# A change to a kernel

A Trainium2 kernel in raw Bass. Each change is traced through the code before it is run; then its result is given, and at the end why.

## The inputs

From the reference program:

~~~python
kernel_name = 'mk_adaln_d1_jaxref_r8_f7d8bc'
~~~

The reference program's inputs, by name, type and shape:

~~~text
L0_attn_x: float32 [16, 512, 128]
L0_attn_Win: float32 [128, 256]
L0_attn_bin_: float32 [256]
L0_attn_Bp: float32 [256, 16]
L0_attn_Cp: float32 [16, 256]
L0_attn_Dp: float32 [256]
L0_attn_Wout: float32 [256, 128]
L0_attn_bout: float32 [128]
L0_ffn_Wr: float32 [128, 8]
L0_ffn_br: float32 [8]
L0_ffn_W1: float32 [8, 128, 512]
L0_ffn_b1: float32 [8, 512]
L0_ffn_g1: float32 [8, 512]
L0_ffn_be1: float32 [8, 512]
L0_ffn_W2: float32 [8, 512, 128]
L0_ffn_b2: float32 [8, 128]
L0_ffn_g2: float32 [8, 128]
L0_ffn_be2: float32 [8, 128]
L0_c: float32 [16, 128]
L0_wmod: float32 [128, 768]
~~~

## The kernel

This version passes the check below. Parts that the changes do not touch are left out, as marked.

~~~python
from contextlib import ExitStack
import concourse.bass as bass
from concourse import mybir
def adaln_ssm_moe_kernel(nc, x_in, win_in, bin_in, bp_in, cp_in, dp_in, wout_in, bout_in, wr_in, br_in,
                         w1_in, b1_in, g1_in, be1_in, w2_in, b2_in, g2_in, be2_in, c_in, wmod_in, out):
    F32, F32R, BF16 = mybir.dt.float32, mybir.dt.float32r, mybir.dt.bfloat16
    I32, U32 = mybir.dt.int32, mybir.dt.uint32
    ALU = mybir.AluOpType
    ACT = mybir.ActivationFunctionType
    AX = mybir.AxisListType.X
    B, L, D = x_in.shape
    P = 128
    J = L // P
    T = B * L
# ... lines 15 to 17 left out
    E, _, F = w1_in.shape
    CF = F // P
    TOPK = 2
    EPS = 1e-5
    DECAY = 0.9
    REGION = T + P
    EXPERT_TILES = TOPK * NT + E - 1
    SPARE = E * REGION
# ... lines 26 to 28 left out
    ROUND1_BATCHES = 4
    GROUP_ENDS = (ROUND1_BATCHES, 7, 10, 13, 14, 15, 16)
    ROUND1 = (ROUND1_BATCHES * J * TOPK * P - E * (P - 1)) // P
    ROUND2 = EXPERT_TILES - ROUND1
    assert ROUND1 % 8 == 0 and GROUP_ENDS[-1] == B and max(ROUND1, ROUND2) <= P
    assert D == P and B % 8 == 0 and E * CF == 4 * J * TOPK
# ... lines 35 to 42 left out
    with ExitStack() as ctx:
# ... lines 44 to 47 left out
        bank = [ctx.enter_context(nc.psum_tensor(f"bank{n}", [P, 512], F32)) for n in range(8)]
        X = sb("X", [P, NT, D])
# ... lines 50 to 52 left out
        SLOTS = 8
        shifts = sb("shifts", [P, SLOTS, 3 * D])
# ... lines 55 to 95 left out
        onesf = sb("onesf", [P, P])
        offs = sb("offs", [P, P], I32)
        ident = sb("ident", [P, P])
        before = sb("before", [P, P], BF16)
# ... lines 100 to 104 left out
        iota_ei = sb("iota_ei", [P, E], I32)
        base_e = sb("base_e", [P, E])
        token_i = sb("token_i", [P, NT], I32)
# ... lines 108 to 117 left out
        assert L == F
# ... lines 119 to 127 left out
        ve12, sq12, hv12, rs12, nm12 = [sb(f"{name}_12", [P, 2, J]) for name in ("ve", "sq", "hv", "rs", "nm")]
# ... lines 129 to 140 left out
        slot = [sb(f"slot_{k}", [P, J, TOPK], I32) for k in range(RING)]
        GROUPS = len(GROUP_ENDS)
        EE = GROUPS * E
        cnt = sb("cnt", [P, EE])
        cnt_i = sb("cnt_i", [P, GROUPS, E], I32)
        nt_i = sb("nt_i", [P, EE], I32)
        nt_f = sb("nt_f", [P, EE])
        ends = sb("ends", [P, EE])
        ones_e = sb("ones_e", [P, EE])
        jump = sb("jump", [P, EE])
        step_of = sb("step_of", [P, EE])
        begin_row = sb("begin_row", [P, EE + 1])
        W1E = 2
        w1_raw = [shifts_flat[:, q * W1E * F:(q + 1) * W1E * F].rearrange("p (e f) -> p e f", e=W1E) for q in range(2)]
        own_tile = sb("own_tile", [P, 1])
        own_e = sb("own_e", [P, 1])
        own_hop = sb("own_hop", [P, 1])
        own_row = sb("own_row", [P, 1])
        past = sb("past", [P, EE])
        hop = sb("hop", [P, EE])
        full = sb("full", [P, E + EE])
        own_turn = sb("own_turn", [P, 1])
        spread = sb("spread", [P, 2, P])
        tile_e = sb("tile_e", [P, EXPERT_TILES])
        experts = sb("experts", [P, EXPERT_TILES], I32)
        tile_row = sb("tile_row", [P, EXPERT_TILES], I32)
        hrow = [sb(f"hrow_{n}", [P, ROW])[:] for n in range(SLOTS)]
# ... lines 168 to 183 left out
        target = [sb(f"target_{n}", [P, 1], I32) for n in range(TARGETS)]
# ... lines 185 to 200 left out
        assert all(tiles_for(b) + 11 <= piece_tile(b, 0) for b in range(EARLY))
# ... lines 202 to 205 left out
        shift_rows = [shifts[:, n, :] for n in range(SLOTS)]
        shift_rows += [of[:, n * 3 * D:(n + 1) * 3 * D] for of in (xi_flat[1], mix_flat) for n in range(2)]
        shift_rows += [scan[0][:, 0:3 * D], scan[1][:, 0:3 * D], spare_gb[0][:, 0:3 * D], spare_gb[1][:, 0:3 * D].bitcast(F32)]
        def ring(i):
            return i % (2 * SLOTS) if i < WIDE_UNTIL else i % SLOTS
# ... lines 211 to 227 left out
        assert EARLY == 11 and LAST == 15 and GROUP_ENDS[-2] == LAST
# ... lines 229 to 236 left out
        shifts_loaded = [sem(f"pair_of_shifts_loaded{n}") for n in range(SLOTS)]
# ... lines 238 to 247 left out
        (x1_ready, n2_ready, t2_done, h2T_ready, back_done, logit_done, rows_ready, logit_ready, best_ready,
         besti_ready, hot_ready, hots_ready, carry_ready, rank_done, placed_ready, slot_ready,
         ids_ready) = [sem(n) for n in (
             "x1_ready", "n2_ready", "t2_done", "h2T_ready", "back_done", "logit_done", "rows_ready", "logit_ready",
             "best_ready", "besti_ready", "hot_ready", "hots_ready", "carry_ready", "rank_done",
             "placed_ready", "slot_ready", "ids_ready")]
# ... lines 254 to 260 left out
        count_done, counts_ready, table_step, spread_ready, spread_done, table_ready, padding_stored = (
            sem("count_done"), sem("counts_ready"), sem("table_step"), sem("spread_ready"), sem("spread_done"),
            sem("table_ready"), sem("padding_stored"))
        hrow_loaded = [sem(f"hrow_loaded{n}") for n in range(SLOTS)]
        (t3_done, h3hi_ready, h3lo_ready, h_done, r_ready, tr_done, rT_ready, y_done, stf_ready, v0_ready, v_ready, sty_ready,
         vg_ready, vs_ready, y_ready, target_ready) = [sem(n) for n in (
             "t3_done", "h3hi_ready", "h3lo_ready", "h_done", "r_ready", "tr_done", "rT_ready", "y_done", "stf_ready", "v0_ready",
# ... lines 268 to 272 left out
        late_gb_ready, late_total_done, late_out_ready, last_sum_ready, last_gb_ready, last_out_ready = (
            sem("late_gb_ready"), sem("late_total_done"), sem("late_out_ready"), sem("last_sum_ready"), sem("last_gb_ready"), sem("last_out_ready"))
        out_stored = sem("out_stored")
        lead_ready, half_gate_ready, gates_ready, last_y_ready = sem("lead_ready"), sem("half_gate_ready"), sem("gates_ready"), sem("last_y_ready")
        early_loaded = [sem(f"early_loaded{q}") for q in range(2)]
        early_y0g_ready, early_sum_ready, early_gb_ready, early_out_ready = (
            sem("early_y0g_ready"), sem("early_sum_ready"), sem("early_gb_ready"), sem("early_out_ready"))
        block = ctx.enter_context(nc.Block())
        PER = 16 * J * TOPK
        def on(i, n):
            return not isinstance(i, int) or 0 <= i < n
# ... lines 284 to 289 stand in the diff
        assert B % RING == 0 and E == B // 2
        def stored(b, k):
            return (b - k) * (PER // RING)
        def norms(s):
            return slice(0 if on(s - 1, EXPERT_TILES) else 1, 2 if on(s - 4, EXPERT_TILES) else 1)
        def run(step, first):
            for s in range(first, LAST1 + 1):
                step(s, s % 2, s // 2, s % RING)
        def run_tiles(step):
            for s in range(FIRST2, LAST2 + 1):
                step(s, s % TURN)
# ... lines 301 to 305 left out
        def _(sp):
# ... lines 307 to 318 left out
            sp.dma_start(br[:], br_in.rearrange("(o e) -> o e", o=1).broadcast_to([P, E])).then_inc(small_loaded, 16)
# ... lines 320 to 348 left out
            sp.dma_start(means[:, 0:E, :], sums_d[1:2].broadcast_to([P, E, D])).then_inc(sums_loaded, 16)
# ... lines 350 to 364 left out
            sp.wait_ge(table_ready, 1)
            starts = [sp.value_load(tile_row[0:1, n:n + 1], min_val=0, max_val=SPARE + (NSPARE - 1) * P) for n in range(SLOTS)]
            for k in range(RING):
                sp.wait_ge(rows_stored[k], stored((ROUND1_BATCHES + RING - 1 - k) // RING * RING + k, k))
            def load_rows(i, n, start):
                sp.dma_start(hrow[n], rows_d[bass.ds(start, P), :]).then_inc(hrow_loaded[n], 16)
            SHIFT_LAG = SLOTS // 2
            def load_shifts(i):
                e = sp.value_load(experts[0:1, i:i + 1], min_val=0, max_val=E - 1)
                if i == SLOTS:
# ... lines 375 to 377 left out
                sp.dma_start(shift_rows[ring(i)], shifts_d[bass.ds(e, 1), :].broadcast_to([P, 3 * D])).then_inc(shifts_loaded[pair(i)], 16)
            def load_next(i):
                start = sp.value_load(tile_row[0:1, i:i + 1], min_val=0, max_val=SPARE + (NSPARE - 1) * P)
                sp.wait_ge(t3_done, i + 1 - SLOTS)
                sp.wait_ge(target_ready, i + 1 - SLOTS)
                load_rows(i, i % SLOTS, start)
                load_shifts(i - SHIFT_LAG)
            for n in range(SLOTS):
                load_rows(n, n, starts[n])
            for n in range(SLOTS - SHIFT_LAG):
# ... lines 388 to 390 left out
            sp.dma_start(gb_rows[:], gates_d.rearrange("o (b d) -> o b d", b=B).broadcast_to([P, B, D])).then_inc(gb_loaded, 16)
            sp.wait_ge(counts_ready, 1)
            for e in range(E):
                n = sp.value_load(cnt_i[0:1, GROUPS - 1, e:e + 1], min_val=0, max_val=T)
                sp.dma_start(rows_d[bass.ds(n + e * REGION, P), :], padding[:]).then_inc(padding_stored, 16)
            for i in range(SLOTS, ROUND1):
                load_next(i)
            sp.wait_ge(table_ready, 2)
# ... lines 399 to 417 left out
            for i in range(ROUND1, EXPERT_TILES):
# ... lines 419 to 438 left out
            sp.wait_ge(y_done, EXPERT_TILES)
# ... lines 440 to 456 left out
        def _(pool):
# ... lines 458 to 464 left out
            for n in range(E // W1E):
# ... lines 466 to 472 left out
                for m in range(PIECES):
                    cut = slice(m * width, (m + 1) * width)
                    pool.wait_ge(w1hi_ready, n * PIECES + m + 1)
                    ins = nc.gpsimd.tensor_tensor(W1lo[:, part, cut], w1_raw[n % 2][:, :, cut], W1hi[:, part, cut], ALU.subtract)
# ... lines 477 to 482 left out
            def store_rows(q, n):
                nc.gpsimd.indirect_dma_start(
                    out=rows_d, out_offset=bass.IndirectOffsetOnAxis(ap=slot[q][:, n // TOPK, n % TOPK:n % TOPK + 1], axis=0),
# ... lines 486 to 496 left out
            def store_results(i):
# ... lines 498 to 504 left out
                nc.gpsimd.indirect_dma_start(
                    out=results_d, out_offset=bass.IndirectOffsetOnAxis(ap=target[i % TARGETS][:], axis=0),
# ... lines 507 to 559 left out
        def _(act):
# ... lines 561 to 563 left out
            for e in range(E):
                ins = nc.scalar.activation(b1_parts[:, e, :], padding[:, 0:1].broadcast_to([P, F]), ACT.Copy)
            ins.then_inc(b1_zeroed, 1)
            def split_b1():
# ... lines 568 to 570 left out
                nc.scalar.activation(onesr[:], onesf[:], ACT.Copy).then_inc(act_setup, 1)
# ... lines 572 to 577 left out
            def mixer_step(s, q, e, k):
# ... lines 579 to 587 left out
                if on(s + 1, B):
                    act.wait_ge(nm_ready, s + 2)
                    if s in (0, 1):
                        normalise(s + 1, n1[1 - q], 0, rs12[:, s, :], nm12[:, s, :], range(J)).then_inc(n1_ready, 1)
                    else:
                        normalise(s + 1, n1[1 - q], J, rs[1 - q], nm[1 - q], range(J)).then_inc(n1_ready, 1)
                if isinstance(s, int) and s == -1:
# ... lines 595 to 615 left out
                if isinstance(s, int) and s == -1:
# ... lines 617 to 686 left out
        def _(dve):
# ... lines 688 to 693 left out
            vec.tensor_scalar(ident[:], offs[:], 0.0, None, ALU.is_equal)
            vec.tensor_scalar(before[:], offs[:], 0.0, None, ALU.is_gt)
            vec.tensor_copy(iota_e[:], iota_ei[:])
            vec.tensor_scalar(base_e[:], iota_ei[:], float(REGION), None, ALU.mult)
            vec.tensor_copy(token[:], token_i[:])
            vec.tensor_scalar(own_tile[:], offs[:, 0:1], -1.0, None, ALU.mult)
            vec.memset(begin_row[:, EE:EE + 1], float(SPARE))
            vec.memset(hots[0][:, J, :], 0.0)
            vec.tensor_scalar(region[0:P // 2, :], iota_ei[0:P // 2, :], float(REGION // P - 1), None, ALU.mult)
            vec.tensor_scalar(region[P // 2:P, :], iota_ei[P // 2:P, :], float(REGION // P + 1), None, ALU.mult)
            vec.memset(onesf[:], 1.0)
            vec.memset(ones_e[:], 1.0)
# ... lines 706 to 709 left out
            assert done[0] == SETUP_PADDING
            dve.wait_ge(pe_setup, 1)
            mark(vec.tensor_copy(cT[:], bank[0][:, 0:B]))
            assert done[0] == SETUP_CT
            def first_mods():
# ... lines 715 to 720 left out
                assert done[0] == SETUP_MOD
# ... lines 722 to 729 left out
                dve.wait_ge(dve_setup, 7)
                vec.scalar_tensor_tensor(mod[:, 2, :], mod_abs[:], 0.25, mod_sign[:], ALU.max, ALU.mult)
                mark(vec.scalar_tensor_tensor(gb_raw[:], gb_abs[:], 0.25, gb_sign[:], ALU.max, ALU.mult))
                assert done[0] == SETUP_GB
            def gains_setup():
                dve.wait_ge(pe_setup, 4)
                vec.tensor_copy(g1T[:], bank[7][:, 0:E * CF])
                vec.tensor_scalar(be1_g1m[:, :, 1], bank[7][:, 0:E * CF], 1.0 / F, None, ALU.mult)
                mark(vec.tensor_copy(be1_g1m[:, :, 0], bank[7][:, E * CF:2 * E * CF]))
                assert done[0] == SETUP_SUMS
                dve.wait_ge(act_setup, 2)
# ... lines 741 to 788 stand in the diff
                vec.tensor_scalar(experts[:, begin:end], tile_of, float(E - 1), None, ALU.min)
                vec.tensor_copy(tile_row[:, begin:end], row_of).then_inc(table_ready, 1)
            def first_stats(b, j):
                if j == 0:
                    dve.wait_ge(x_loaded[b * XL // B] if b else first_x_loaded, 16)
                ins = vec.bn_stats(st[b % 2][:, J + j, :], X[:, b * J + j:b * J + j + 1, :])
                if j == J - 1:
                    ins.then_inc(first_stats_ready, 1)
            def first_mv(b):
                dve.wait_ge(first_stats_ready, b + 1)
                dve.nop(nofuse=True)
                for j in range(J, 2 * J):
                    ins = vec.bn_aggr(mv[b % 2][:, j, :], st[b % 2][:, j, :])
                ins.then_inc(first_mv_ready, 1)
            def first_norm(b):
# ... lines 804 to 822 stand in the diff
            def scale_w2(s, m):
                n = (s - W2_FROM) * W2_PIECES + m
                if 0 <= n < E * CF:
                    if n == 0:
                        dve.wait_ge(sums_loaded, 16)
                    ins = vec.scalar_tensor_tensor(W2[:, n:n + 1, :], W2[:, n:n + 1, :], g1T[:, n:n + 1],
                                                   means[:, n // CF:n // CF + 1, :], ALU.mult, ALU.subtract)
                    if m == W2_PIECES - 1 or n == E * CF - 1:
                        ins.then_inc(w2_ready, 1)
            def copy_sums(half):
                part = slice(half * E // 2, (half + 1) * E // 2)
# ... lines 834 to 837 left out
            def mixer_step(s, q, e, k):
# ... lines 839 to 847 left out
                    vec.tensor_tensor_scan(scan[p][:], decay[:], bank[3][:], 0.0, ALU.mult, ALU.add).then_inc(scan_ready, 1)
                if s == 1:
                    first_norm(3)
                    gains_setup()
                if s == SUMS_FROM + E // 2:
                    copy_sums(0)
                if s == SUMS_FROM + E:
                    copy_sums(1)
                if on(c, B):
                    dve.wait_ge(logit_done, c + 1)
                    vec.tensor_tensor(logit[p][:], bank[7][:, 0:J * E].rearrange("p (j e) -> p j e", j=J),
# ... lines 859 to 864 stand in the diff
                    for j in range(J):
# ... lines 866 to 871 stand in the diff
                    for j in range(J):
                        ins = vec.max_index(besti[p][:, j, :], best[:, c * J + j, :], logit[p][:, j, :])
                    ins.then_inc(besti_ready, 1)
                if following:
                    first_stats(s + 3, 0)
                if on(c, B):
                    dve.wait_ge(besti_ready, c + 1)
                    vec.tensor_tensor(
                        hot[p][:], iota_e[:].rearrange("p (a b e) -> p a b e", a=1, b=1).broadcast_to([P, J, TOPK, E]),
                        besti[p][:, :, 0:TOPK].rearrange("p j (k o) -> p j k o", o=1).broadcast_to([P, J, TOPK, E]),
                        ALU.is_equal).then_inc(hot_ready, 1)
# ... lines 883 to 894 left out
                    dve.wait_ge(x1_ready, s)
                    dve.nop(nofuse=True)
                    for j in range(J):
                        ins = vec.bn_stats(st[q][:, j, :], X[:, bass.ds(a * J + j, 1), :])
                    ins.then_inc(stats_ready, 1)
                if following:
                    first_stats(s + 3, 1)
                if on(a, B):
                    dve.wait_ge(stats_ready, s)
                    dve.nop(nofuse=True)
                    for j in range(J):
# ... lines 906 to 911 stand in the diff
                        vec.tensor_tensor(sq[q][:, both], rs[q][:, both], rs[q][:, both], ALU.mult).then_inc(newton[n][0], 1)
                def times_v(n):
                    if any_norm:
                        dve.wait_ge(newton[n][0], root)
                        vec.scalar_tensor_tensor(hv[q][:, both], sq[q][:, both], -0.5 * 0.375 ** 3 if n else 1.0, ve[q][:, both],
                                                 ALU.mult, ALU.mult).then_inc(newton[n][1], 1)
                def cube():
                    if any_norm:
                        dve.wait_ge(newton[0][1], root)
                        vec.scalar_tensor_tensor(sq[q][:, both], hv[q][:, both], 10.0 / 3.0, hv[q][:, both], ALU.subtract,
                                                 ALU.mult).then_inc(cube_ready, 1)
# ... lines 923 to 936 left out
                if following:
                    first_stats(s + 3, 2)
                if any_norm:
                    dve.wait_ge(ve_ready, root)
                    if on(s, B):
                        dve.wait_ge(n1_ready, s + 1)
                    if on(s - 3, B):
                        dve.wait_ge(n2_ready, s - 2)
                    vec.tensor_scalar(rs[q][:, both].bitcast(I32), ve[q][:, both].bitcast(I32), -0.5, float(0x5F3759DF),
                                      ALU.mult, ALU.add).then_inc(guess_ready, 1)
                if following:
# ... lines 948 to 959 stand in the diff
                                      .broadcast_to([P, J, TOPK, E]), ALU.mult).then_inc(placed_ready, 1)
                cube()
                if following:
                    first_mv(s + 3)
                refine(0)
                if on(c, B):
                    with nc.allow_low_precision(reason="a whole number up to 64"):
                        vec.tensor_reduce(hots[q][:, J, :], hots[p][:].rearrange("p j e -> p e j"), axis=AX,
                                          op=ALU.add).then_inc(carry_ready, 1)
                square(1)
                if on(c, B):
                    dve.wait_ge(placed_ready, c + 1)
                    with nc.allow_low_precision(reason="one whole number below 2**24 and zeros"):
# ... lines 973 to 985 stand in the diff
            dve.wait_ge(dve_setup, SETUP_GB)
            dve.wait_ge(small_loaded, 16 * 9)
            vec.tensor_scalar(ga_bout[:], mod[:, 2, :], boutc[:], None, ALU.mult)
            dve.wait_ge(pe_setup, 3)
            mark(vec.tensor_tensor(cpT[:], bank[3][:, 0:CI * NS].rearrange("p (c s) -> p c s", c=CI), bp[:], ALU.mult))
            dve.wait_ge(dve_setup, SETUP_GB + 1)
            mark(vec.tensor_reduce(ccol[:], cpT[:], axis=AX, op=ALU.add))
            dve.wait_ge(dve_setup, SETUP_GB + 2)
            vec.tensor_scalar(fcol[:], dcol[:], -DECAY, None, ALU.mult)
            mark(vec.tensor_tensor(ecol[:], ccol[:], dcol[:], ALU.add))
# ... lines 996 to 1000 left out
            assert done[0] == SETUP_MIX
# ... lines 1002 to 1006 left out
            vec.tensor_tensor(lead[:], best[:, :, 0], best[:, :, 1], ALU.subtract).then_inc(lead_ready, 1)
            dve.wait_ge(table_ready, 1)
            def target_of(i, n):
                dve.wait_ge(hrow_loaded[n], (i + SLOTS - n) * (16 // SLOTS))
                if i >= TARGETS:
                    dve.wait_ge(results_stored[pair(i - TARGETS)], 16 * pair_uses(i - TARGETS))
                vec.scalar_tensor_tensor(target[i % TARGETS][:], hrow[n][:, D + 1:D + 2], tile_e[:, i:i + 1],
                                         hrow[n][:, D:D + 1], ALU.not_equal, ALU.add).then_inc(target_ready, 1)
            def last_y(i, p):
                k = ring(i)
                dve.wait_ge(vg_ready, i + 1)
                dve.wait_ge(rse_ready, i + 4)
                dve.wait_ge(results_stored[k // 2], 16 * pair_uses(last_user(i)))
                vec.scalar_tensor_tensor(wide(y[k]), wide(vg[p][:]), rse[p][:, 1:2], wide(shift_rows[k][:, 2 * D:3 * D]),
# ... lines 1021 to 1026 stand in the diff
                    dve.wait_ge(shifts_loaded[pair(s - 3)], 16 * pair_uses(s - 3))
                    dve.wait_ge(rse_ready, s - 2)
                    vec.scalar_tensor_tensor(wide(v0[p]), wide(bank[4 + p][:, 0:D]), rse[q][:, 0:1],
                                             wide(shift_rows[k3][:, 0:D]), ALU.mult, ALU.add).then_inc(v0_ready, 1)
                if on(s - 2, EXPERT_TILES) or on(s - 5, EXPERT_TILES):
                    both = norms(s - 1)
                    dve.wait_ge(sde_ready, s - 1)
                    if on(s - 7, LAST_SHIFTED):
                        dve.wait_ge(vs_ready, s - 6)
                    vec.reciprocal(rse[p][:, both], sde[p][:, both]).then_inc(rse_ready, 1)
                if on(s - 5, EXPERT_TILES):
                    vec.scalar_tensor_tensor(wide(vg[p][:]), wide(v[p][:]), mve[p][:, 1, 0:1], wide(shift_rows[ring(s - 5)][:, D:2 * D]),
                                             ALU.subtract, ALU.mult).then_inc(vg_ready, 1)
                    if s - 5 >= LAST_SHIFTED:
                        last_y(s - 5, p)
                if on(s + 1, EXPERT_TILES):
                    dve.wait_ge(h3hi_ready, s + 2)
                    vec.tensor_tensor(h3lo[p][:], bank[6 + p][:, 0:P], h3hi[p][:], ALU.subtract).then_inc(h3lo_ready, 1)
                if on(s - 4, EXPERT_TILES):
                    dve.wait_ge(v_ready, s - 3)
                    dve.nop(nofuse=True)
                    vec.bn_stats(sty[q][:], v[q][:]).then_inc(sty_ready, 1)
                if on(s - 1, EXPERT_TILES):
                    dve.wait_ge(r_ready, s)
                    dve.nop(nofuse=True)
                    vec.bn_stats(stf[p][:], r[p][:]).then_inc(stf_ready, 1)
                if on(s - 4, EXPERT_TILES):
# ... lines 1054 to 1059 stand in the diff
                    dve.wait_ge(stf_ready, s)
                    dve.nop(nofuse=True)
                    ins = vec.bn_aggr(mve[q][:, 0, :], stf[p][:])
                if on(s - 1, EXPERT_TILES) or on(s - 4, EXPERT_TILES):
                    ins.then_inc(mve_ready, 1)
                for b, j in pieces_at(s - 1):
                    early_sum(b, j)
                if s == EXPERT_TILES + 2:
# ... lines 1068 to 1081 stand in the diff
                vec.tensor_scalar(gate[:, 0, :], gate[:, 0, :], 0.5, 0.5, ALU.mult, ALU.add).then_inc(gates_ready, 1)
            def early_sum(b, j):
                dve.wait_ge(early_y0g_ready, b * J + j + 1)
                if b >= 2 and j == 0:
                    dve.wait_ge(early_gb_ready, (b - 1) * J)
                ins = vec.scalar_tensor_tensor(ysum[b % 2][:, j, :], early01[b % 2][:, j, D:2 * D],
                                               gate[:, 1, b * J + j:b * J + j + 1], y0g[b % 2][:, j, :], ALU.mult, ALU.add)
                ins.then_inc(early_sum_ready, 1)
            def late_sum(b, groups):
                for j in groups:
                    dve.wait_ge(early_y0g_ready, b * J + j + 1)
# ... lines 1093 to 1103 left out
            def late_gb_of(b):
# ... lines 1105 to 1111 left out
                vec.tensor_tensor(late_gb[b], ysum[b % 2][:], gb_rows[:, b:b + 1, :].broadcast_to([P, J, D]),
# ... lines 1113 to 1118 left out
            for h in range(2):
# ... lines 1120 to 1123 left out
                vec.tensor_tensor(late_gb[LAST][:, part, :], ysum[LAST % 2][:, part, :],
                                  gb_rows[:, LAST:B, :].broadcast_to([P, HALF, D]), ALU.mult).then_inc(last_gb_ready, 1)
# ... lines 1126 to 1128 left out
        def _(pe):
            mm, tr = nc.tensor.matmul, nc.tensor.transpose
            pe.wait_ge(dve_setup, SETUP_PADDING)
            pe.wait_ge(act_setup, 1)
            tr(bank[0][:, 0:B], c_act[:], ident[0:B, 0:B]).then_inc(pe_setup, 1)
            def keep_busy(times):
                for _ in range(times):
                    mm(bank[6][:, 0:P], ident[:], ident[:], start=True, stop=True)
# ... lines 1137 to 1139 left out
            for n in range(5):
                mm(bank[4][:, n * B:(n + 1) * B], wmod[:, n * D:(n + 1) * D], cT[:], start=True, stop=True)
            mm(bank[4][0:B, D:2 * D], cT[:], wmod[:, 5 * D:6 * D], start=True, stop=True).then_inc(pe_setup, 1)
            keep_busy(3)
            pe.wait_ge(small_loaded, 16 * 9)
            for ch in range(CI):
                ins = tr(bank[3][:, ch * NS:(ch + 1) * NS], cp[:, ch * P:(ch + 1) * P], ident[0:NS, 0:NS])
            ins.then_inc(pe_setup, 1)
            keep_busy(3)
            def gains():
                pe.wait_ge(gains_loaded, 48)
                tr(bank[7][:, 0:E * CF], g1r[:], ident[0:E * CF, 0:E * CF])
                tr(bank[7][:, E * CF:2 * E * CF], be1r[:], ident[0:E * CF, 0:E * CF]).then_inc(pe_setup, 1)
            def sums_of(e):
# ... lines 1154 to 1158 left out
                for ch in range(CF):
                    ins = mm(bank[4][0:2, e * D % 512:e * D % 512 + D], be1_g1m[:, e * CF + ch, :],
# ... lines 1161 to 1163 left out
            def transpose_batch(to, of):
                for j in range(J):
                    ins = tr(bank[to][:, j * P:(j + 1) * P], of(j), ident[:])
                return ins
            def mixer_step(s, q, e, k):
                p = 1 - q
                if on(s, B):
                    pe.wait_ge(h1T_ready, s + 1)
                    mm(bank[1][:], win[:, 0:P], h1T[q][:], start=True, stop=True).then_inc(xi0_done, 1)
                    mm(bank[2][:], win[:, P:2 * P], h1T[q][:], start=True, stop=True).then_inc(xi1_done, 1)
                if on(s - 1, B):
                    pe.wait_ge(mix_ready, s)
                    transpose_batch(5, lambda j: mixT[p][:, j * P:(j + 1) * P]).then_inc(mix_done, 1)
                if on(s - 2, B):
                    pe.wait_ge(n2_ready, s - 1)
                    if on(s - 3, B):
                        pe.wait_ge(rows_ready, s - 2)
                    transpose_batch(6, lambda j: n2[q][:, j, :]).then_inc(t2_done, 1)
                if on(s - 3, B):
                    acc = bank[7][:, J * E:2 * J * E].rearrange("p (j e) -> p j e", j=J)
                    pe.wait_ge(hots_ready, s - 2)
# ... lines 1185 to 1191 stand in the diff
                    mm(acc, ones[:], region[:].rearrange("p (o e) -> p o e", o=1).broadcast_to([P, J, E]), start=False, stop=False)
                    for j in range(J - 1):
                        mm(acc[:, j + 1:J, :], ones[:], hots[p][:, j:j + 1, :].broadcast_to([P, J - 1 - j, E]),
                           start=False, stop=False)
                    if on(s - 4, B):
                        pe.wait_ge(carry_ready, s - 3)
                    mm(acc, ones[:], hots[p][:, J:J + 1, :].broadcast_to([P, J, E]),
                       start=False, stop=True).then_inc(rank_done, 1)
                if isinstance(s, int) and s == 0:
                    pe.wait_ge(dve_setup, SETUP_MIX)
                if on(s, B):
                    pe.wait_ge(xi0_ready, s + 1)
                    mm(bank[3][:], wz[:, 0, :], xi[q][:, 0, :], start=True, stop=False)
                    pe.wait_ge(xi1_ready, s + 1)
                    mm(bank[3][:], wz[:, 1, :], xi[q][:, 1, :], start=False, stop=False)
                    mm(bank[3][:, 1:L], wv[:, 0, :], xi[q][:, 0, 0:L - 1], start=False, stop=False)
                    mm(bank[3][:, 1:L], wv[:, 1, :], xi[q][:, 1, 0:L - 1], start=False, stop=True).then_inc(z_done, 1)
# ... lines 1209 to 1211 left out
                if on(s - 2, B):
                    pe.wait_ge(h2T_ready, s - 1)
                    if on(s - 3, B):
                        pe.wait_ge(placed_ready, s - 2)
                    for j in range(J):
                        ins = mm(bank[7][:, j * E:(j + 1) * E], h2T[q][:, j * P:(j + 1) * P], wr[:], start=True, stop=True)
                    ins.then_inc(logit_done, 1)
                    transpose_batch(6, lambda j: h2T[q][:, j * P:(j + 1) * P]).then_inc(back_done, 1)
                if isinstance(s, int) and s == -1:
# ... lines 1221 to 1227 left out
            mm(bank[5][:, 0:E], ones[:], hots[B % 2][:, J, :], start=True, stop=True).then_inc(count_done, 1)
            pe.wait_ge(placed_ready, B)
# ... lines 1230 to 1233 left out
            pe.wait_ge(table_ready, 1)
# ... lines 1235 to 1240 left out
            def expert_step(s, n):
                q, p = n % 2, 1 - n % 2
                if on(s + 1, EXPERT_TILES):
                    row_slot = (n + 1) % SLOTS
                    pe.wait_ge(hrow_loaded[row_slot], (s + 1 + SLOTS - row_slot) * (16 // SLOTS))
                    tr(bank[6 + p][:, 0:P], hrow[row_slot][:, 0:D], ident[:]).then_inc(t3_done, 1)
                if on(s, EXPERT_TILES):
# ... lines 1248 to 1252 left out
                    mm(h, onesr[:], b1_parts[:, bass.ds(e, 1), :], start=True, stop=False)
                    mm(h, h3hi[q][:], W1hi[:, bass.ds(e, 1), :], start=False, stop=False)
                    mm(h, h3hi[q][:], W1lo[:, bass.ds(e, 1), :], start=False, stop=False)
                    mm(h, h3lo[q][:], W1hi[:, bass.ds(e, 1), :], start=False, stop=True).then_inc(h_done, 1)
                if on(s + 1, EXPERT_TILES):
                    load_expert(s + 1)
                if on(s - 1, EXPERT_TILES):
                    pe.wait_ge(r_ready, s)
                    for ch in range(CF):
                        ins = tr(bank[3 * q][:, ch * P:(ch + 1) * P], r[p][:, ch * P:(ch + 1) * P], ident[:])
                    ins.then_inc(tr_done, 1)
                if on(s - 2, EXPERT_TILES):
                    e2 = expert_of[s - 2]
                    acc = bank[4 + q][:, 0:D].rearrange("p (o d) -> p o d", o=1)
# ... lines 1267 to 1280 stand in the diff
            pe.wait_ge(rT_ready, EXPERT_TILES)
            for b in range(EARLY, LAST):
                mm(late_total[b], ident[:], X[:, tiles(b), :], start=True, stop=False)
            for b in range(EARLY, LAST):
                pe.wait_ge(late_gb_ready, b - EARLY + 1)
                mm(late_total[b], ident[:], late_gb[b], start=False, stop=True).then_inc(late_total_done, 1)
SETUP_PADDING, SETUP_CT, SETUP_MOD, SETUP_GB, SETUP_MIX, SETUP_SUMS, SETUP_END = 2, 3, 4, 8, 12, 13, 14
_INS = ['L0_attn_x', 'L0_attn_Win', 'L0_attn_bin_', 'L0_attn_Bp', 'L0_attn_Cp', 'L0_attn_Dp', 'L0_attn_Wout',
        'L0_attn_bout', 'L0_ffn_Wr', 'L0_ffn_br', 'L0_ffn_W1', 'L0_ffn_b1', 'L0_ffn_g1', 'L0_ffn_be1', 'L0_ffn_W2',
        'L0_ffn_b2', 'L0_ffn_g2', 'L0_ffn_be2', 'L0_c', 'L0_wmod']
def kernel(**inputs):
# ... lines 1292 to 1305 left out
~~~

## The check

Each version is built for the chip and then run in the instruction-level simulator with its race detector on. The run must end, and the outputs must be finite and agree with the reference within bounds. A version can fail by a data race, a semaphore race, a deadlock, NaN or inf, wrong values, a read of memory that it has not written, or a refusal by the build. The simulator fills memory that was never written with NaN and refuses most reads of bytes that still belong to an earlier tile.

## Change 1, to the kernel above

~~~diff
--- before.py
+++ after.py
@@ -284,6 +284,9 @@
         FIRST1, LAST1 = -2, B + 2
         SUMS_FROM, W2_FROM, W2_PIECES = 2, 12, 5
         W2_STEPS = -(-E * CF // W2_PIECES)
+        TABLE1_FROM, TABLE1_WRITTEN = ROUND1_BATCHES + 4, ROUND1_BATCHES + 4
+        TABLE2_STEPS = 13
+        assert TABLE2_STEPS % 2 == 1 and TABLE2_STEPS + SLOTS <= ROUND1
         assert SUMS_FROM + E + 2 <= W2_FROM and W2_FROM + W2_STEPS <= LAST1 + 1
         TURN = 8
         FIRST2, LAST2 = -1, EXPERT_TILES + 4
@@ -741,48 +744,92 @@
                 mark(vec.tensor_tensor(b1lo[:], b1f[:], b1hi[:], ALU.subtract))
                 assert done[0] == SETUP_END
             ticks = [0]
-            def link(ins):
+            def after_table_steps():
+                dve.wait_ge(table_step, ticks[0])
+            def table_step_done(ins):
                 ins.then_inc(table_step, 1)
                 ticks[0] += 1
-                dve.wait_ge(table_step, ticks[0])
-            def spread_table(parts):
-                ends_, past_, hop_, jump_ = [t[:, 0:parts] for t in (ends, past, hop, jump)]
-                link(vec.tensor_tensor_scan(ends_, ones_e[:, 0:parts], nt_f[:, 0:parts], 0.0, ALU.mult, ALU.add))
-                vec.tensor_scalar(past_, ends_, own_tile[:], None, ALU.is_le)
-                link(vec.scalar_tensor_tensor(hop_, ends_, own_tile[:], jump_, ALU.is_le, ALU.mult))
-                vec.tensor_reduce(own_e[:], past_, axis=AX, op=ALU.add)
-                link(vec.tensor_reduce(own_hop[:], hop_, axis=AX, op=ALU.add))
-                link(vec.scalar_tensor_tensor(own_row[:], own_tile[:], float(P), own_hop[:], ALU.mult, ALU.add))
-                if parts > E:
-                    vec.tensor_reduce(own_turn[:], past[:, E - 1:parts - E:E], axis=AX, op=ALU.add)
-                    link(vec.tensor_tensor(own_row[:], own_row[:], begin_row[:, 0:1], ALU.add))
-                    link(vec.scalar_tensor_tensor(own_e[:], own_turn[:], -float(E), own_e[:], ALU.mult, ALU.add))
+            def ends_of(parts):
+                table_step_done(vec.tensor_tensor_scan(ends[:, 0:parts], ones_e[:, 0:parts], nt_f[:, 0:parts], 0.0, ALU.mult, ALU.add))
+            def passed(parts):
+                vec.tensor_scalar(past[:, 0:parts], ends[:, 0:parts], own_tile[:], None, ALU.is_le)
+                table_step_done(vec.scalar_tensor_tensor(hop[:, 0:parts], ends[:, 0:parts], own_tile[:], jump[:, 0:parts], ALU.is_le, ALU.mult))
+            def own_sums(parts):
+                vec.tensor_reduce(own_e[:], past[:, 0:parts], axis=AX, op=ALU.add)
+                table_step_done(vec.tensor_reduce(own_hop[:], hop[:, 0:parts], axis=AX, op=ALU.add))
+            def own_first_row():
+                table_step_done(vec.scalar_tensor_tensor(own_row[:], own_tile[:], float(P), own_hop[:], ALU.mult, ALU.add))
+            def spread_out():
                 vec.tensor_scalar(spread[:, 0, :], ident[:], own_e[:], None, ALU.mult)
-                vec.tensor_scalar(spread[:, 1, :], ident[:], own_row[:], None, ALU.mult).then_inc(spread_ready, 1)
-            def round1_table():
-                dve.wait_ge(placed_ready, ROUND1_BATCHES + 1)
-                link(vec.tensor_scalar(nt_i[:, 0:E], cnt_i[:, 0, :], P.bit_length() - 1, None, ALU.logical_shift_right))
-                link(vec.tensor_copy(nt_f[:, 0:E], nt_i[:, 0:E]))
-                vec.tensor_copy(full[:, E:2 * E], nt_f[:, 0:E])
-                link(vec.tensor_scalar(jump[:, 0:E], nt_f[:, 0:E], -float(P), float(REGION), ALU.mult, ALU.add))
-                spread_table(E)
-                link(vec.scalar_tensor_tensor(hop[:, 0:E], full[:, E:2 * E], float(ROUND1), ends[:, 0:E], ALU.add, ALU.subtract))
-                link(vec.scalar_tensor_tensor(full[:, 0:E], hop[:, 0:E], 0.0, full[:, E:2 * E], ALU.max, ALU.min))
-            def round2_table():
-                dve.wait_ge(count_done, 1)
-                vec.tensor_copy(cnt_i[:, GROUPS - 1, :], bank[5][:, 0:E]).then_inc(counts_ready, 1)
-                dve.wait_ge(counts_ready, 1)
-                link(vec.tensor_scalar(cnt[:], cnt_i[:].rearrange("p g e -> p (g e)"), float(P - 1), None, ALU.add))
-                link(vec.tensor_copy(nt_i[:], cnt[:]))
-                link(vec.tensor_scalar(nt_i[:], nt_i[:], P.bit_length() - 1, None, ALU.logical_shift_right))
-                link(vec.tensor_copy(full[:, E:E + EE], nt_i[:]))
-                vec.tensor_tensor(nt_f[:], full[:, E:E + EE], full[:, 0:EE], ALU.subtract)
-                link(vec.scalar_tensor_tensor(
-                    begin_row[:, 0:EE].rearrange("p (g e) -> p g e", e=E), full[:, 0:EE].rearrange("p (g e) -> p g e", e=E), float(P),
-                    base_e[:].rearrange("p (o e) -> p o e", o=1).broadcast_to([P, GROUPS, E]), ALU.mult, ALU.add))
-                link(vec.tensor_tensor(step_of[:], begin_row[:, 1:EE + 1], begin_row[:, 0:EE], ALU.subtract))
-                link(vec.scalar_tensor_tensor(jump[:], nt_f[:], -float(P), step_of[:], ALU.mult, ALU.add))
-                spread_table(EE)
+                ins = vec.tensor_scalar(spread[:, 1, :], ident[:], own_row[:], None, ALU.mult)
+                ins.then_inc(spread_ready, 1)
+            def round1_table(s, m):
+                n = (s - TABLE1_FROM) * 5 + m
+                if not 0 <= n < 10:
+                    return
+                if n == 0:
+                    dve.wait_ge(placed_ready, ROUND1_BATCHES + 1)
+                else:
+                    after_table_steps()
+                if n == 0:
+                    table_step_done(vec.tensor_scalar(nt_i[:, 0:E], cnt_i[:, 0, :], P.bit_length() - 1, None, ALU.logical_shift_right))
+                if n == 1:
+                    table_step_done(vec.tensor_copy(nt_f[:, 0:E], nt_i[:, 0:E]))
+                if n == 2:
+                    vec.tensor_copy(full[:, E:2 * E], nt_f[:, 0:E])
+                    table_step_done(vec.tensor_scalar(jump[:, 0:E], nt_f[:, 0:E], -float(P), float(REGION), ALU.mult, ALU.add))
+                if n == 3:
+                    ends_of(E)
+                if n == 4:
+                    passed(E)
+                if n == 5:
+                    own_sums(E)
+                if n == 6:
+                    own_first_row()
+                if n == 7:
+                    spread_out()
+                if n == 8:
+                    table_step_done(vec.scalar_tensor_tensor(hop[:, 0:E], full[:, E:2 * E], float(ROUND1), ends[:, 0:E], ALU.add, ALU.subtract))
+                if n == 9:
+                    table_step_done(vec.scalar_tensor_tensor(full[:, 0:E], hop[:, 0:E], 0.0, full[:, E:2 * E], ALU.max, ALU.min))
+            def round2_table(n):
+                if n == 0:
+                    dve.wait_ge(count_done, 1)
+                    vec.tensor_copy(cnt_i[:, GROUPS - 1, :], bank[5][:, 0:E]).then_inc(counts_ready, 1)
+                if n == 1:
+                    dve.wait_ge(counts_ready, 1)
+                if n > 1:
+                    after_table_steps()
+                if n == 1:
+                    table_step_done(vec.tensor_scalar(cnt[:], cnt_i[:].rearrange("p g e -> p (g e)"), float(P - 1), None, ALU.add))
+                if n == 2:
+                    table_step_done(vec.tensor_copy(nt_i[:], cnt[:]))
+                if n == 3:
+                    table_step_done(vec.tensor_scalar(nt_i[:], nt_i[:], P.bit_length() - 1, None, ALU.logical_shift_right))
+                if n == 4:
+                    table_step_done(vec.tensor_copy(full[:, E:E + EE], nt_i[:]))
+                if n == 5:
+                    vec.tensor_tensor(nt_f[:], full[:, E:E + EE], full[:, 0:EE], ALU.subtract)
+                    table_step_done(vec.scalar_tensor_tensor(
+                        begin_row[:, 0:EE].rearrange("p (g e) -> p g e", e=E), full[:, 0:EE].rearrange("p (g e) -> p g e", e=E), float(P),
+                        base_e[:].rearrange("p (o e) -> p o e", o=1).broadcast_to([P, GROUPS, E]), ALU.mult, ALU.add))
+                if n == 6:
+                    table_step_done(vec.tensor_tensor(step_of[:], begin_row[:, 1:EE + 1], begin_row[:, 0:EE], ALU.subtract))
+                if n == 7:
+                    ends_of(EE)
+                    table_step_done(vec.scalar_tensor_tensor(jump[:], nt_f[:], -float(P), step_of[:], ALU.mult, ALU.add))
+                if n == 8:
+                    passed(EE)
+                if n == 9:
+                    own_sums(EE)
+                if n == 10:
+                    vec.tensor_reduce(own_turn[:], past[:, E - 1:EE - E:E], axis=AX, op=ALU.add)
+                    own_first_row()
+                if n == 11:
+                    vec.tensor_tensor(own_row[:], own_row[:], begin_row[:, 0:1], ALU.add)
+                    table_step_done(vec.scalar_tensor_tensor(own_e[:], own_turn[:], -float(E), own_e[:], ALU.mult, ALU.add))
+                if n == 12:
+                    spread_out()
             def write_table(of, begin, end):
                 tile_of, row_of = of[:, P:P + end - begin], of[:, 2 * P:2 * P + end - begin]
                 vec.tensor_copy(tile_e[:, begin:end], tile_of)
@@ -804,19 +851,22 @@
                 for j in range(J):
                     first_stats(b, j)
                 first_mv(b)
+            def table_link(ins):
+                table_step_done(ins)
+                after_table_steps()
             def roots_of_1_and_2():
                 for n in range(2):
                     dve.wait_ge(first_mv_ready, n + 2)
                     ins = vec.tensor_scalar(ve12[:, n, :], mv[1 - n][:, J:2 * J, 1], EPS, None, ALU.add)
-                link(ins)
-                link(vec.tensor_scalar(rs12[:].bitcast(I32), ve12[:].bitcast(I32), -0.5, float(0x5F3759DF), ALU.mult, ALU.add))
-                link(vec.tensor_tensor(sq12[:], rs12[:], rs12[:], ALU.mult))
-                link(vec.scalar_tensor_tensor(hv12[:], sq12[:], 1.0, ve12[:], ALU.mult, ALU.mult))
-                link(vec.scalar_tensor_tensor(sq12[:], hv12[:], 10.0 / 3.0, hv12[:], ALU.subtract, ALU.mult))
-                link(vec.scalar_tensor_tensor(rs12[:], sq12[:], 5.0, rs12[:], ALU.add, ALU.mult))
-                link(vec.tensor_tensor(sq12[:], rs12[:], rs12[:], ALU.mult))
-                link(vec.scalar_tensor_tensor(hv12[:], sq12[:], -0.5 * 0.375 ** 3, ve12[:], ALU.mult, ALU.mult))
-                link(vec.scalar_tensor_tensor(rs12[:], hv12[:], 1.5 * 0.375, rs12[:], ALU.add, ALU.mult))
+                table_link(ins)
+                table_link(vec.tensor_scalar(rs12[:].bitcast(I32), ve12[:].bitcast(I32), -0.5, float(0x5F3759DF), ALU.mult, ALU.add))
+                table_link(vec.tensor_tensor(sq12[:], rs12[:], rs12[:], ALU.mult))
+                table_link(vec.scalar_tensor_tensor(hv12[:], sq12[:], 1.0, ve12[:], ALU.mult, ALU.mult))
+                table_link(vec.scalar_tensor_tensor(sq12[:], hv12[:], 10.0 / 3.0, hv12[:], ALU.subtract, ALU.mult))
+                table_link(vec.scalar_tensor_tensor(rs12[:], sq12[:], 5.0, rs12[:], ALU.add, ALU.mult))
+                table_link(vec.tensor_tensor(sq12[:], rs12[:], rs12[:], ALU.mult))
+                table_link(vec.scalar_tensor_tensor(hv12[:], sq12[:], -0.5 * 0.375 ** 3, ve12[:], ALU.mult, ALU.mult))
+                table_link(vec.scalar_tensor_tensor(rs12[:], hv12[:], 1.5 * 0.375, rs12[:], ALU.add, ALU.mult))
                 for n in range(2):
                     vec.scalar_tensor_tensor(nm12[:, n, :], mv[1 - n][:, J:2 * J, 0], -1.0, rs12[:, n, :], ALU.mult,
                                              ALU.mult).then_inc(nm_ready, 1)
@@ -859,6 +909,7 @@
                                       br[:].rearrange("p (o e) -> p o e", o=1).broadcast_to([P, J, E]),
                                       ALU.add).then_inc(logit_ready, 1)
                 scale_w2(s, 0)
+                round1_table(s, 0)
                 if on(c, B):
                     dve.wait_ge(logit_ready, c + 1)
                     dve.nop(nofuse=True)
@@ -866,6 +917,7 @@
                         ins = vec.max(best[:, c * J + j, :], logit[p][:, j, :])
                     ins.then_inc(best_ready, 1)
                 scale_w2(s, 1)
+                round1_table(s, 1)
                 if on(c, B):
                     dve.wait_ge(best_ready, c + 1)
                     dve.nop(nofuse=True)
@@ -906,6 +958,7 @@
                         ins = vec.bn_aggr(mv[q][:, j, :], st[q][:, j, :])
                     ins.then_inc(mv_ready, 1)
                 scale_w2(s, 2)
+                round1_table(s, 2)
                 def square(n):
                     if any_norm:
                         dve.wait_ge(newton[0][2] if n else guess_ready, root)
@@ -948,12 +1001,13 @@
                     first_stats(s + 3, 3)
                 square(0)
                 scale_w2(s, 3)
+                round1_table(s, 3)
                 times_v(0)
                 if on(c, B):
                     dve.wait_ge(rank_done, c + 1)
                     if c in GROUP_ENDS[:-1]:
                         vec.tensor_copy(cnt_i[:, GROUP_ENDS.index(c), :], bank[7][:, COUNTS])
-                    if c == ROUND1_BATCHES + 1:
+                    if c == TABLE1_WRITTEN:
                         write_table(bank[7], 0, ROUND1)
                     vec.tensor_tensor(placed[p][:], hot[p][:],
                                       bank[7][:, J * E:2 * J * E].rearrange("p (j o e) -> p j o e", j=J, o=1)
@@ -973,13 +1027,12 @@
                         vec.tensor_reduce(slot[k3][:], placed[p][:], axis=AX, op=ALU.add).then_inc(slot_ready, 1)
                 times_v(1)
                 scale_w2(s, 4)
+                round1_table(s, 4)
                 refine(1)
                 if any_norm:
                     dve.wait_ge(newton[1][2], root)
                     vec.scalar_tensor_tensor(nm[q][:, both], mv[q][:, both, 0], -1.0, rs[q][:, both], ALU.mult,
                                              ALU.mult).then_inc(nm_ready, 1)
-                if c == ROUND1_BATCHES:
-                    round1_table()
             first_norm(0)
             mixer_step(FIRST1, 0, FIRST1 // 2, FIRST1 % RING)
             first_mods()
@@ -1021,6 +1074,11 @@
                                          ALU.mult, ALU.add).then_inc(last_y_ready, 1)
             def expert_step(s, n):
                 q, p = n % 2, 1 - n % 2
+                if s == TABLE2_STEPS + 1:
+                    dve.wait_ge(spread_done, 2)
+                    dve.wait_ge(y_done, TABLE2_STEPS - 1)
+                    write_table(bank[5], ROUND1, EXPERT_TILES)
+                    dve.wait_ge(table_ready, 2)
                 if on(s - 3, EXPERT_TILES):
                     k3 = ring(s - 3)
                     dve.wait_ge(y_done, s - 2)
@@ -1054,6 +1112,8 @@
                     dve.wait_ge(sty_ready, s - 3)
                     dve.nop(nofuse=True)
                     ins = vec.bn_aggr(mve[q][:, 1, :], sty[q][:])
+                if on(s, TABLE2_STEPS):
+                    round2_table(s)
                 if on(s - 3, EXPERT_TILES):
                     target_of(s - 3, (n - 3) % SLOTS)
                 if on(s - 1, EXPERT_TILES):
@@ -1068,14 +1128,8 @@
                     late_sum(EARLY, range(HALF))
                 if s == EXPERT_TILES + 3:
                     late_sum(EARLY, range(HALF, J))
-                if isinstance(s, int) and s == 0:
-                    round2_table()
                 if isinstance(s, int) and s == 4:
                     all_gates()
-                if isinstance(s, int) and s == 2:
-                    dve.wait_ge(spread_done, 2)
-                    write_table(bank[5], ROUND1, EXPERT_TILES)
-                    dve.wait_ge(table_ready, 2)
             def all_gates():
                 dve.wait_ge(half_gate_ready, 1)
                 vec.tensor_scalar(gate[:, 1, :], gate[:, 0, :], -0.5, 0.5, ALU.mult, ALU.add)
@@ -1185,7 +1239,7 @@
                     if isinstance(s, int) and s - 3 in GROUP_ENDS[:-1]:
                         pe.wait_ge(carry_ready, s - 3)
                         mm(bank[7][:, COUNTS], ones[:], hots[p][:, J, :], start=True, stop=True)
-                    if isinstance(s, int) and s - 3 == ROUND1_BATCHES + 1:
+                    if isinstance(s, int) and s - 3 == TABLE1_WRITTEN:
                         pe.wait_ge(spread_ready, 1)
                         mm(bank[7][:, P:3 * P], onesf[:], spread[:].rearrange("p t i -> p (t i)"), start=True, stop=True).then_inc(spread_done, 1)
                     mm(acc, before[:], hots[p][:, 0:J, :], start=True, stop=False)
@@ -1267,14 +1321,14 @@
                     pe.wait_ge(rT_ready, s - 1)
                     if on(s - 4, EXPERT_TILES):
                         pe.wait_ge(v0_ready, s - 3)
+                    if s == TABLE2_STEPS:
+                        pe.wait_ge(spread_ready, 2)
+                        mm(bank[5][:, P:3 * P], onesf[:], spread[:].rearrange("p t i -> p (t i)"), start=True, stop=True).then_inc(spread_done, 1)
                     for ch in range(CF):
                         ins = mm(acc, rT[q][:, ch * P:(ch + 1) * P], W2[:, bass.ds(e2 * CF + ch, 1), :],
                                  start=(ch == 0), stop=(ch == CF - 1))
                     ins.then_inc(y_done, 1)
-                if isinstance(s, int) and s == 1:
-                    pe.wait_ge(spread_ready, 2)
-                    mm(bank[5][:, P:3 * P], onesf[:], spread[:].rearrange("p t i -> p (t i)"), start=True, stop=True).then_inc(spread_done, 1)
-                if isinstance(s, int) and s == 2:
+                if s == TABLE2_STEPS + 2:
                     pe.wait_ge(table_ready, 2)
             run_tiles(expert_step)
             pe.wait_ge(r_ready, EXPERT_TILES)
~~~

### Trace

1. Hunks in order.
 - Constants: `TABLE1_FROM`, `TABLE1_WRITTEN`, `TABLE2_STEPS` and an assert.
 - VectorE table code: `link`/`spread_table` become pieces; `round1_table(s, m)` and `round2_table(n)` issue one piece per call. Touches `nt_i`, `nt_f`, `full`, `jump`, `ends`, `past`, `hop`, `own_*`, `begin_row`, `spread`; `table_step`, `spread_ready`, `counts_ready`.
 - `roots_of_1_and_2`: `link` becomes `table_link`.
 - Five `round1_table(s, m)` calls in the mixer; the table 1 write moves from c = 5 to c = 8; the end-of-step call goes.
 - Expert step: `write_table(bank[5], ...)` moves from s = 2 to the start of s = 14; `round2_table(s)` runs at s = 0..12.
 - TensorE mixer: the first spread matmul moves to batch 8 (bank 7).
 - TensorE expert: the second spread matmul moves from the end of s = 1 to s = 13 before y (bank 5); the `table_ready` 2 wait moves from s = 2 to s = 15.

2. Constants. L = F gives CF = J, so `E * CF == 4 * J * TOPK` gives E = 8. B = 16. With 512 columns per bank, J = 4. NT = 64, EXPERT_TILES = 135. ROUND1 = (4096 - 1016) // 128 = 24 and ROUND2 = 111. GROUPS = 7, EE = 56. The new assert reads 13 odd and 13 + 8 = 21 <= 24, so it holds.

3. Round 1 trips. n = (s - 8) * 5 + m: s = 8 gives 0..4, s = 9 gives 5..9, and all five calls are unconditional. The definition of c is left out. TensorE ranks batch s - 3 from `hots[p]`, and VectorE uses `logit[p]` with the same parity, so c = s - 3 fits. Is `cnt_i[:, 0, :]` written before n = 0? The copy is at c = 4, s = 7, ahead of the fifth `placed_ready` increment; n = 0 at s = 8 waits `dve.wait_ge(placed_ready, ROUND1_BATCHES + 1)` = 5. Closed by that wait.

4. Read-after-write inside round 1. The Trainium skill (VectorE page) warns that the pipeline drain does not make a same-engine read-after-write safe, so each link needs its semaphore.
 - n = 0 writes `nt_i`; n = 1 waits `table_step` and writes `nt_f`; n = 2 waits and writes `full` and `jump`, both from `nt_f`.
 - n = 3 writes `ends`, n = 4 `past` and `hop`, n = 5 `own_e` and `own_hop`, n = 6 `own_row`, n = 7 `spread`.
 - n = 8 rewrites `hop` after n = 5's read was waited on, and reads `full` and `ends`. n = 9 reads `hop` after n = 8's increment.
 - In the pairs the first write has no increment, but the next instruction on the strict-FIFO queue carries one, and the reader waits for that.
 Each n > 0 waits for every earlier tick. Closed.

5. Ticks. `ticks[0]` counts in emission order. `table_link` increments and waits at once, so the roots keep their old chain. Only VectorE's table steps and roots increment `table_step`, and each wait takes the total so far. At n = 7 of round 2 two increments precede one wait; the wait asks for both. No other increment can meet it.

6. Table 1 handoff. TensorE at s = 11 waits `spread_ready` 1, raised by VectorE at s = 9. VectorE at s = 9 needs only ranks up to batch 6, from TensorE s = 9. There is no cycle. The matmul writes bank 7 columns 128..383; `acc` uses 32..63. Could its start flag destroy an open group? It sits before `mm(acc, before[:], ..., start=True, stop=False)`, so none is open; clearing bits leaves data. VectorE at c = 8 waits `rank_done` 9, raised by a later matmul, and TensorE matmuls complete in order. The next logit write waits `placed_ready` 9, after the table reads. SP and TensorE wait for `table_ready` 1, merely later.

7. Round 2 counts in bank 5. n = 0 waits `count_done`, copies bank 5 columns 0..7 and raises `counts_ready`; n = 1 waits for it, so all of `cnt_i` is settled. The removed TensorE wait at s = 1 used to hold bank 5 until after this copy. What holds it now? y uses bank 4 + q, so bank 5 is first overwritten at s = 3. Before that the h matmuls of tile 3 read `h3lo`, written by VectorE at step 2, after step 0's copy. The wait lines before h are left out, but the untouched matmul reads `h3lo[q]`, whose increment is `h3lo_ready`. That dependency orders the copy.

8. Round 2 chain. n = 2 and 3 handle `nt_i`, n = 4 `full`, n = 5 `nt_f` and `begin_row`, n = 6 `step_of`. n = 7 writes `ends` from `nt_f`, and `jump` from `nt_f` and `step_of`; neither reads the other. n = 8 waits for both. n = 9 writes `own_e` and `own_hop`; n = 10 `own_turn` and `own_row`; n = 11 updates `own_row` and `own_e`; n = 12 spreads. Is `own_turn` visible at n = 11? Its reduce precedes the incremented `own_row` instruction, and n = 11 waits. The slice `past[:, E - 1:EE - E:E]` is 7:48:8, six columns as before. Round 1's `full[:, 0:E]` is read at n = 5, covered by the waits from n = 2 on. Rewriting `spread` at n = 12 follows VectorE's earlier `rank_done` wait, which came after the first spread matmul.

9. Second spread matmul. s = 13 gives n = 5, q = 1, so `acc` is in bank 5, columns 0..127; the spread takes 128..383. Is VectorE still reading bank 5? Tile 9's y was the last there, written at s = 11. The matmul stands after `pe.wait_ge(v0_ready, s - 3)` = 10, which means tiles 0..9 have been read. The y group's start flag afterwards clears bits, not the spread's data.

10. Reading it. VectorE at s = 14 waits `spread_done` 2 and `y_done` 12. TensorE's s = 13 makes tile 11, y_done 12, so no matmul is writing bank 5. TensorE's next write there is s = 15, which waits `v0_ready` 12, for tile 11, issued by VectorE at s = 14 after `write_table`. Collision is closed on both sides. The columns read, P to P + 111 and 2P to 2P + 111, were all written.

11. Deadlock. TensorE s = 13 waits `spread_ready` 2 from VectorE s = 12. That step needs y_done 10 (TensorE s = 11), `h3hi` of tile 13 (transposed at s = 12) and r of tile 11: nothing behind s = 13's wait. VectorE s = 14's y_done 12 is the same value tile 11's own v0 wait asks for. TensorE s = 15 waits `table_ready` 2 from VectorE s = 14. No cycle.

12. Supply from SP. `load_next` runs 8..23 before SP's `table_ready` 2 wait. Tile 14, needed by TensorE s = 13, asks `target_ready` 7, given at VectorE s = 9. The last, i = 23, asks `target_ready` 16, at VectorE s = 18, after the table. Shifts reach entry 19 there, all round 1. Tile 24's expert is loaded by TensorE at s = 23 and its target made at s = 27, both after the table. Columns 24..134 written at s = 14 do not meet the columns below 24 read concurrently.

13. Build. Operands and engines are the old instructions regrouped, and new names are defined before their calls. Whether a left-out line still calls `link` cannot be seen; every printed use is converted.

14. Weighing. No fault was found. The riskiest access is the spread matmul and table read sharing bank 5 with y at s = 13 and 14. It is closed by `v0_ready` 10 before it, `y_done` 12 at the read, and tile 11's v0 before the bank's next write. The forecast is a pass.

Verdict before the run: it passes the check (chance of passing: 90 in 100).

### Result

The version passed the check.

## Why change 1 passed

A near version failed with a data race:

~~~text
PsumBankConflict: PSUM bank conflict (core 0): DVE READ(bank5) and the earlier PE WRITE(bank5) both use PSUM bank 5, partitions 0-31, and nothing orders them: the earlier instruction is PE instruction #750 and engine DVE is only synchronized with PE instructions through #746.
Prior Instruction I-15276 :  PE Matmult out=[dt.float32@bank5_set:[[512, 128], [1, 128]]] in=[dt.float32@W2_set:R[PE_tmp_15274][[4096, 128], [1, 128]], dt.float32@h2T_1_set+384:[[512, 128], [1, 128]]] start_tensor_calc=False stop_tensor_calc=True tile_size=(128, 128) tile_position=(0, 0)  update:S[y_done]++1
[cut]
~~~

From that version to this one:

~~~diff
--- before.py
+++ after.py
@@ -1077,4 +1077,5 @@
                 if s == TABLE2_STEPS + 1:
                     dve.wait_ge(spread_done, 2)
+                    dve.wait_ge(y_done, TABLE2_STEPS - 1)
                     write_table(bank[5], ROUND1, EXPERT_TILES)
                     dve.wait_ge(table_ready, 2)
~~~

The risk is bank 5. At `s == TABLE2_STEPS`, which is 13, TensorE has q = 1, so `acc` lies in bank 5. It issues the spread matmul into columns 128 to 383 with `.then_inc(spread_done, 1)`, and then the four y matmuls of tile 11 into columns 0 to 127 of the same bank. `spread_done` therefore says nothing about those four.

VectorE at step 14 reads the spread in `write_table(bank[5], ROUND1, EXPERT_TILES)`. `dve.wait_ge(y_done, TABLE2_STEPS - 1)` asks for 12, and the last matmul of tile 11 is the twelfth `y_done`. TensorE's next write to bank 5, at s = 15, waits for `v0_ready` 12, which VectorE raises at step 14 after the table.

The near version lacks only the `y_done` wait. Its message names a DVE read of bank 5 against PE #750, a matmul on `W2` that updates `y_done`, with DVE synchronized through #746. That fits the spread matmul at #746 and four y matmuls after it. The DVE instruction is cut off; it is likely the first bank read in `write_table`.

The rule is in the message and on the Trainium skill's PSUM page: two engines on one bank and quadrant must be ordered, disjoint columns included.

The trace in hindsight. The forecast was right. Step 10 decided it: it paired the spread read with tile 11's y matmuls, not merely with the spread matmul, and closed both sides with `y_done` 12 and `v0_ready` 12. The near version's message confirms the first side. Its operand `h2T_1_set+384` with `stop_tensor_calc=True` also fits the fourth 128-column chunk, as step 2's J = 4 requires.

Step 7 rested on the left-out wait lines before the h matmuls, step 3 on a left-out definition of `c`, and step 13 on left-out lines that might still call `link`. The pass settles these for the build and the simulator; a chip run of this version is not run.

To carry over. When a matmul whose result another engine reads moves in front of other matmuls into the same PSUM bank and quadrant, check that the reader waits for the last of those matmuls too, or that those matmuls wait for the reader, even if their columns are disjoint, and that the next write to that bank and quadrant waits for the reader.
